# A change to a kernel

A Trainium2 kernel in raw Bass. Each change is traced through the code before it is run; then its result is given, and at the end why.

## The inputs

From the reference program:

~~~python
kernel_name = 'mk_gnn_resnorm_d2_gnn_r8_28f723'
~~~

The reference program's inputs, by name, type and shape:

~~~text
x: float32 [6250, 128]
src: int32 [100000]
dst: int32 [100000]
edge_weight: float32 [100000]
L0_gnn_W1: float32 [128, 128]
L0_gnn_b1: float32 [128]
L0_gnn_W2: float32 [256, 128]
L0_gnn_b2: float32 [128]
L0_gnn_W3: float32 [128, 128]
L0_gnn_b3: float32 [128]
L1_gnn_W: float32 [128, 128]
L1_gnn_b: float32 [128]
~~~

## The kernel

This version passes the check below. Parts that the changes do not touch are left out, as marked.

~~~python
import concourse.bass as bass
from concourse import mybir
from contextlib import ExitStack
P = 128
D = 128
N = 6250
E = 100000
H = -(-N // P)
NP = P * H
HX = -(-H // 4) * 4
GT = 4
GE = GT * P
TA = 2 * GT
PA = 98
T = PA * TA
EP = T * P
G = T // GT
# ... lines 18 to 31 stand in the diff
F32 = mybir.dt.float32
I32 = mybir.dt.int32
U8 = mybir.dt.uint8
U16 = mybir.dt.uint16
def gnn_kernel(nc, x, src, dst, edge_weight, W1, b1, W2, b2, W3, b3, WL, bL, out):
    ds = bass.ds
    IOA = bass.IndirectOffsetOnAxis
    with ExitStack() as ctx:
        def sb(name, shape, dt=F32):
            return ctx.enter_context(nc.sbuf_tensor(name, shape, dt))
        def psum(name, shape):
            return ctx.enter_context(nc.psum_tensor(name, shape, F32))
        def sem(name):
            return ctx.enter_context(nc.semaphore(name))
        def dram(name, shape, dt=F32):
            return nc.dram_tensor(name, shape, dt, kind="Internal").ap()
        q_tab = dram("q_tab", [NP, D])
        c_tab = dram("c_tab", [CROWS + NP, D])
# ... lines 50 to 56 stand in the diff
        ident = sb("ident", [P, P])
# ... lines 58 to 63 stand in the diff
        spare = sb("spare", [P, H])
        trash = sb("trash", [P, 1])
        zeros = sb("zeros", [P, CROWS * D // P // ZP])
        w1 = sb("w1", [P, D])
        w2 = sb("w2", [P, 2, D])
        wpq = sb("wpq", [P, 2, D])
        w3 = sb("w3", [P, D])
        wl = sb("wl", [P, D])
        wlT = sb("wlT", [P, D])
        bias = sb("bias", [P, 3])
        bl_bc = sb("bl_bc", [P, D])
        dst_i = sb("dst_i", [PA, EPA], I32)
        src_i = sb("src_i", [PA, EPA], I32)
        w_a = sb("w_a", [PA, EPA])
        dst_f = sb("dst_f", [PA, EPA])
        src_f = sb("src_f", [PA, EPA])
        prev_i = sb("prev_i", [PA, 1], I32)
        prev_f = sb("prev_f", [PA, 1])
        cont = sb("cont", [PA, EPA])
        cid = sb("cid", [PA, EPA])
        cid_off = sb("cid_off", [PA, 1])
        base_f = sb("base_f", [PA, TA])
        base_i = sb("base_i", [PA, TA], I32)
        rel = sb("rel", [PA, EPA])
        opens = rel
        rel_u8 = sb("rel_u8", [PA, EPA], U8)
# ... lines 90 to 104 stand in the diff
        res = q_sb
# ... lines 106 to 122 stand in the diff
        rstd = sb("rstd", [P, H])
        eps = sb("eps", [P, 1])
        src_idx = sb("src_idx", [P, UN, GT], I32)
        row_bc = sb("row_bc", [P, UN, 2 * GE], U8)
        win = sb("win", [P, UN, GT, D])
        qg = sb("qg", [P, UN, GT, D])
        oh = sb("oh", [P, 2, GE])
        junk = sb("junk", [P, GT, P])
        dup = sb("dup", [P, GT])
        move = sb("move", [P, GT])
        m1 = sb("m1", [P, 2, GE])
        m2 = sb("m2", [P, 2, GE])
        run = sb("run", [P, 2, GE])
# ... lines 136 to 141 stand in the diff
        s_ps = psum("s_ps", [P, 2, GE])
        by_col = lambda a: a[:, :, :].rearrange("p a (b d) -> p (a b) d", d=D)
# ... lines 144 to 163 stand in the diff
        idx_done = sem("idx_done")
        row_ld = [sem(f"row_ld{s}") for s in range(UN)]
        win_ld = [sem(f"win_ld{s}") for s in range(UN)]
        q_ld = [sem(f"q_ld{s}") for s in range(UN)]
        oh_done, m1_done, relu1, z_done, relu2, run_done, t_done, run_ev = map(
            sem, ("oh_done", "m1_done", "relu1", "z_done", "relu2", "run_done", "t_done", "run_ev"))
        run_st = [sem(f"run_st{s}") for s in range(UN)]
        dup_done, move_done = sem("dup_done"), sem("move_done")
        seg_ld = [sem(f"seg_ld{k}") for k in range(CH)]
        x1_sum, var_done, std_done, x1_done = map(sem, ("x1_sum", "var_done", "std_done", "x1_done"))
        res_done, res_st = sem("res_done"), sem("res_st")
        x1T_done, x1T_sb, y_done, y_sb, y_scat = map(sem, ("x1T_done", "x1T_sb", "y_done", "y_sb", "y_scat"))
        row2_ld = [sem(f"row2_ld{s}") for s in range(UN)]
        win2_ld = [sem(f"win2_ld{s}") for s in range(UN)]
        sel_done, mt_done, mt_ev, msg_done, msg_ev = map(sem, ("sel_done", "mt_done", "mt_ev", "msg_done", "msg_ev"))
        acc_add = [sem(f"acc_add{k}") for k in range(NACC)]
        acc_ld = [sem(f"acc_ld{k}") for k in range(len(acc_sb))]
        half_sum, other_half, acc_sum, var2_done, std2_done, out_done = map(
            sem, ("half_sum", "other_half", "acc_sum", "var2_done", "std2_done", "out_done"))
        out_st = [sem(f"out_st{k}") for k in range(len(acc_sb))]
# ... lines 184 to 187 left out
        def i_of(i, r):
            return i + r // UN
        def runs(i, r):
            return not isinstance(i, int) or 0 <= UN * i + r < G
# ... lines 192 to 239 stand in the diff
                    pool.wait_ge(m1_done, grp(i, r - UN) + 1)
                pool.sem_inc(pool_waited, 1)
                for j in range(GT):
                    pool.indirect_dma_start(qg[:, r, j, :], None, q_tab[:, :],
                                            IOA(ap=src_idx[:, r, j:j + 1], axis=0)).then_inc(q_ld[r], 16)
            for r in range(UN):
                gather(0, r)
            with pool.Fori(1, IT) as i:
# ... lines 248 to 251 left out
            for h in range(H):
                pool.indirect_dma_start(rows[:, h, :], None, seg_tab[:, :],
                                        IOA(ap=end_i[:, h:h + 1], axis=0)).then_inc(seg_ld[h // CH], 16)
            for h in range(H):
                if h % CH == 0:
                    pool.wait_ge(y_sb, h // CH + 1)
                pool.indirect_dma_start(c_tab[:, :], IOA(ap=crow_i[:, h:h + 1], axis=0), y[:, h, :], None).then_inc(y_scat, 16)
            pool.wait_ge(acc_zero, 16 * ZP * NACC)
            pool.wait_ge(res_st, 16 * CH)
            def scatter(i, r):
                pool.wait_ge(idx_done, G + 2 + grp(i, r) + 1)
                pool.wait_ge(msg_ev, grp(i, r) + 1)
                for j in range(GT):
# ... lines 265 to 267 left out
                    pool.indirect_dma_start(acc_tab[j][:, :], IOA(ap=src_idx[:, r, j:j + 1], axis=0), msg[:, r, j, :], None,
                                            compute_op=ALU.add).then_inc(acc_add[j], 16)
            for r in range(UN):
                scatter(0, r)
            with pool.Fori(1, IT) as i:
                for r in range(UN):
                    scatter(i, r)
            for c in range(CH):
                k = c % len(acc_sb)
                pool.wait_ge(acc_ld[k], 16 * NACC * (c // len(acc_sb) + 1))
                nc.gpsimd.tensor_tensor(acc_sb[k][:, 0:CH, :], acc_sb[k][:, 0:CH, :], acc_sb[k][:, CH:2 * CH, :], ALU.add).then_inc(half_sum, 1)
        @block.sync
        def _(sp):
            ev = lambda a: a[0:(PA - 1) * EPA].rearrange("(p j) -> p j", j=EPA)
            tail = lambda a: a[(PA - 1) * EPA:E].rearrange("(a j) -> a j", a=1)
            cut = 96
            sp.wait_ge(pads_set, 4)
            for a, sbuf, s in ((dst, dst_i, dst_ld), (src, src_i, src_ld), (edge_weight, w_a, w_ld)):
                sp.dma_start(sbuf[0:cut, :], ev(a)[0:cut, :]).then_inc(s, 16)
                sp.dma_start(sbuf[cut:PA - 1, :], ev(a)[cut:PA - 1, :]).then_inc(s, 16)
# ... lines 288 to 312 stand in the diff
            def windows(i, r, sems):
                sp.sem_inc(sp_waited, 1)
                _, bases = nc.values_load_multi_w_load_instructions(
                    base_row[0:1, ds(GT * grp(i, r), GT)], engines=bass.OrderedEngineSet([mybir.EngineType.SP]), min_val=0, max_val=NP,
                    skip_runtime_bounds_check_because="a count of segments opened before a tile is below the count of nodes")
                for j, base in enumerate(bases):
                    sp.dma_start(win[:, r, j, :], c_tab[ds(base, P), :]).then_inc(sems[r], 16)
            def load0(i, r):
# ... lines 321 to 323 left out
                sp.dma_start(row_bc[:, r, :], seg_row_tab.rearrange("g a e -> g (a e)")[ds(grp(i, r), 1), :].to_broadcast([P, 2 * GE])).then_inc(row_ld[r], 16)
# ... lines 325 to 329 left out
            with sp.Fori(1, IT) as i:
# ... lines 331 to 347 left out
            with sp.Fori(1, IT) as i:
                for r in range(UN):
                    load1(i, r)
            for k in range(NACC):
                sp.wait_ge(acc_add[k], 16 * G)
            for c in range(CH):
                s = c % len(acc_sb)
                if c >= len(acc_sb):
                    sp.wait_ge(out_st[s], 16 * outs(c - len(acc_sb)))
                for k in range(NACC):
                    sp.dma_start(acc_sb[s][:, k * CH:(k + 1) * CH, :], node(acc_tab[k][0:NP, :])[:, c * CH:(c + 1) * CH, :]).then_inc(acc_ld[s], 16)
            for k in range(len(acc_sb)):
                last = max(c for c in range(CH) if c % len(acc_sb) == k)
                sp.wait_ge(out_st[k], 16 * outs(last))
        @block.scalar
        def _(act):
            for sbuf, a in ((w1[:], W1), (w2[:], W2.rearrange("(k p) d -> p k d", p=P)), (w3[:], W3), (wl[:], WL),
                            (bias[:, 0:1], b1.rearrange("(p a) -> p a", a=1)), (bias[:, 1:2], b2.rearrange("(p a) -> p a", a=1)),
# ... lines 366 to 388 stand in the diff
                if old(i, r - 2):
                    act.wait_ge(z_done, grp(i, r - 2) + 1)
                nc.scalar.activation(m1[:, s, :], m1_ps[:, s, :], ACT.Relu, bias=bias[:, 1:2]).then_inc(relu1, 1)
            def relu_2(i, r):
# ... lines 393 to 396 left out
                nc.scalar.activation(m2[:, s, :], z_ps[:, s, :], ACT.Relu, bias=bias[:, 2:3]).then_inc(relu2, 1)
            def store(i, r):
# ... lines 399 to 401 left out
                nc.scalar.activation(run_e[:, r % UN, :, :], t_ps[:, r % 2, :].rearrange("p (t d) -> p t d", d=D), ACT.Copy).then_inc(run_ev, 1)
                act.wait_ge(run_ev, grp(i, r) + 1)
                act.dma_start(seg_tab.rearrange("(g t e) d -> g e t d", e=P, t=GT)[ds(grp(i, r), 1)].rearrange("a e t d -> (a e) t d"),
                              run_e[:, r % UN, :, :]).then_inc(run_st[r % UN], 16)
            def step0(i, r):
                for part, lag in ((relu_1, 0), (relu_2, 1), (store, 3)):
                    if runs(i, r - lag):
                        part(i, r - lag)
# ... lines 410 to 416 left out
            def root(c, var, done):
                act.wait_ge(var, c + 1)
                cols = slice(c * CH, (c + 1) * CH)
                nc.scalar.activation(std[:, cols], mv[:, cols, 1], ACT.Sqrt, bias=eps[:]).then_inc(done, 1)
            for c in range(CH + 2):
# ... lines 422 to 428 left out
                if c >= 2:
                    act.wait_ge(y_done, c - 1)
                    nc.scalar.activation(y[:, (c - 2) * CH:(c - 1) * CH, :], y_ps[c % 2][:, 0:CH, :], ACT.Copy).then_inc(y_sb, 1)
            def mix_ev(i, r):
# ... lines 433 to 436 left out
                nc.scalar.activation(m1[:, s, :], m1_ps[:, s, :], ACT.Copy).then_inc(mt_ev, 1)
            def message_ev(i, r):
# ... lines 439 to 443 left out
                nc.scalar.activation(msg[:, r % UN, :, :], z_ps[:, s, :].rearrange("p (t d) -> p t d", d=D), ACT.Copy).then_inc(msg_ev, 1)
# ... lines 445 to 448 left out
                    message_ev(i, r - 1)
            for r in range(UN):
                step1(0, r)
            with act.Fori(1, IT) as i:
# ... lines 453 to 472 stand in the diff
            def link(ins):
                chain[0] += 1
                ins.then_inc(dve_own, 1)
# ... lines 476 to 502 stand in the diff
            cidv = cid[:, :].rearrange("p (k e) -> p k e", e=P)
            V.tensor_copy(base_i[:], cidv[:, :, 0])
            link(V.tensor_copy(base_f[:], cidv[:, :, 0]))
# ... lines 506 to 548 stand in the diff
                s = r % 2
                dve.wait_ge(row_ld[r % UN], 16 * (i + 1))
                if old(i, r - 2):
                    dve.wait_ge(m1_done, grp(i, r - 2) + 1)
                V.tensor_scalar(oh[:, s, :], row_bc[:, r % UN, 0:GE], iota_p[:], None, ALU.is_equal).then_inc(oh_done, 1)
            def scan(i, r):
# ... lines 555 to 559 left out
                if old(i, r - 1):
                    dve.wait_ge(run_done, grp(i, r))
                    first = run[:, 1 - s, GE - 1:GE]
                V.tensor_tensor_scan(run[:, s, :], row_bc[:, r % UN, GE:2 * GE], m2[:, s, :], first, ALU.mult, ALU.max).then_inc(run_done, 1)
# ... lines 564 to 580 left out
            def moments(c, v, done):
                for h in range(CH):
                    last = V.bn_stats(part[:, h, :], v[:, h, :])
                link(last)
                for h in range(CH):
                    last = V.bn_aggr(mv[:, c * CH + h, :], part[:, h, :])
                last.then_inc(done, 1)
            def normalise(c, v, rooted, done):
                cols = slice(c * CH, (c + 1) * CH)
                dve.wait_ge(rooted, c + 1)
                link(V.reciprocal(rstd[:, cols], std[:, cols]))
                for h in range(CH):
                    n = c * CH + h
                    last = V.tensor_scalar(v[:, h, :], v[:, h, :], mv[:, n, 0:1], rstd[:, n:n + 1], ALU.subtract, ALU.mult)
                last.then_inc(done, 1)
            for c in range(CH + 1):
                if c < CH:
                    dve.wait_ge(seg_ld[c], 16 * CH)
                    for h in range(c * CH, (c + 1) * CH):
                        last = V.scalar_tensor_tensor(x1[:, h, :], rows[:, h, :], full[:, h:h + 1], x_sb[:, h, :], ALU.mult, ALU.add)
# ... lines 601 to 608 left out
            def selections(i, r):
# ... lines 610 to 617 left out
                for j in range(GT):
                    row, col = tile_src(j)
                    last = V.tensor_scalar(sel[:, s, j * P:(j + 1) * P], row, col, w_t[:, ds(GT * grp(i, r) + j, 1)], ALU.is_equal, ALU.mult)
# ... lines 621 to 623 left out
                for j in range(GT):
                    row, col = tile_src(j)
                    last = V.scalar_tensor_tensor(junk[:, j, :], row, col, before[:], ALU.is_equal, ALU.mult, accum_out=dup[:, j:j + 1])
                last.then_inc(dup_done, 1)
            def accumulator_rows(i, r):
# ... lines 629 to 634 left out
                V.tensor_tensor(src_idx[:, r, :], move[:], src_t[:, ds(GT * grp(i, r), GT)], ALU.add).then_inc(idx_done, 1)
# ... lines 636 to 640 left out
            with dve.Fori(1, IT) as i:
                for r in range(UN):
                    step1(i, r)
            for c in range(CH + 1):
                if c < CH:
                    k = c % len(acc_sb)
                    a = acc_sb[k]
                    dve.wait_ge(acc_ld[k], 16 * NACC * (c // len(acc_sb) + 1))
                    V.tensor_tensor(a[:, 2 * CH:3 * CH, :], a[:, 2 * CH:3 * CH, :], a[:, 3 * CH:4 * CH, :], ALU.add).then_inc(other_half, 1)
                    dve.wait_ge(half_sum, c + 1)
                    dve.wait_ge(other_half, c + 1)
                    V.tensor_tensor(a[:, 0:CH, :], a[:, 0:CH, :], a[:, 2 * CH:3 * CH, :], ALU.add).then_inc(acc_sum, 1)
                    dve.wait_ge(acc_sum, c + 1)
                    moments(c, a[:, 0:CH, :], var2_done)
                if c >= 1:
                    normalise(c - 1, acc_sb[(c - 1) % len(acc_sb)][:, 0:CH, :], std2_done, out_done)
# ... lines 657 to 698 stand in the diff
                pe.wait_ge(win_ld[r], 16 * GT * (i + 1))
                pe.wait_ge(oh_done, grp(i, r) + 1)
                if old(i, r - 2):
                    pe.wait_ge(relu1, grp(i, r - 2) + 1)
                for j in range(GT):
                    c = slice(j * P, (j + 1) * P)
                    mm(m1_ps[:, s, c], lhsT=qg[:, r, j, :], rhs=ident[:], start=True, stop=False)
                    last = mm(m1_ps[:, s, c], lhsT=win[:, r, j, :], rhs=oh[:, s, c], start=False, stop=True)
                last.then_inc(m1_done, 1)
            def second(i, r):
# ... lines 709 to 712 left out
                mm(z_ps[:, s, :], lhsT=w3[:], rhs=m1[:, s, :], start=True, stop=True).then_inc(z_done, 1)
            def by_edge(i, r):
# ... lines 715 to 718 left out
                for j in range(GT):
                    c = slice(j * P, (j + 1) * P)
                    last = nc.tensor.transpose(t_ps[:, s, c], run[:, s, c], ident[:])
                last.then_inc(t_done, 1)
            def step0(i, r):
                for part, lag in ((gathered, 0), (second, 1), (by_edge, 3)):
                    if runs(i, r - lag):
                        part(i, r - lag)
            for r in range(UN):
                step0(0, r)
            with pe.Fori(1, IT) as i:
                for r in range(UN):
# ... lines 731 to 736 stand in the diff
                    if c >= 2:
                        pe.wait_ge(x1T_sb, c - 1)
                    for h in range(CH):
                        last = nc.tensor.transpose(x1T_ps[c % 2][:, h, :], x1[:, c * CH + h, :], ident[:])
                    last.then_inc(x1T_done, 1)
                if c >= 1:
# ... lines 743 to 745 left out
                    for h in range(CH):
                        last = mm(y_ps[(c - 1) % 2][:, h, :], lhsT=x1T[(c - 1) % 2][:, h, :], rhs=wlT[:], start=True, stop=True)
                    last.then_inc(y_done, 1)
            def mix(i, r):
# ... lines 750 to 753 left out
                for j in range(GT):
                    c = slice(j * P, (j + 1) * P)
                    last = mm(m1_ps[:, s, c], lhsT=oh[:, s, c], rhs=sel[:, s, c], start=True, stop=True)
                last.then_inc(mt_done, 1)
            def message(i, r):
# ... lines 759 to 763 left out
                for j in range(GT):
                    c = slice(j * P, (j + 1) * P)
                    last = mm(z_ps[:, s, c], lhsT=m1[:, s, c], rhs=win[:, r % UN, j, :], start=True, stop=True)
# ... lines 767 to 794 left out
~~~

## The check

Each version is built for the chip and then run in the instruction-level simulator with its race detector on. The run must end, and the outputs must be finite and agree with the reference within bounds. A version can fail by a data race, a semaphore race, a deadlock, NaN or inf, wrong values, a read of memory that it has not written, or a refusal by the build. The simulator fills memory that was never written with NaN and refuses most reads of bytes that still belong to an earlier tile.

## Change 1, to the kernel above

~~~diff
--- before.py
+++ after.py
@@ -18,14 +18,17 @@
 UN = 4
 IT = G // UN
 EPA = TA * P
-LASTN = N - (P - 1) * H
+LASTN = N - (H - 1) * P
 LASTE = E - (PA - 1) * EPA
 CH = 7
+CN = CH * P
+XL = 16
 CROWS = NP + P
 NACC = GT
 ZP = 5
 EPS = 1e-5
-assert H == CH * CH and G % UN == 0 and 0 < LASTE <= EPA and 0 < LASTN <= H
+WEIGHTS, CONSTS = 8, 13
+assert H == CH * CH and G % UN == 0 and 0 < LASTE <= EPA and 0 < LASTN <= P
 ALU = mybir.AluOpType
 ACT = mybir.ActivationFunctionType
 AX_X = mybir.AxisListType.X
@@ -50,7 +53,6 @@
         seg_tab = dram("seg_tab", [EP, D])
         acc_tab = [dram(f"acc_tab{k}", [CROWS, D]) for k in range(NACC)]
         dst_tab = dram("dst_tab", [T, P])
-        last_tab = dram("last_tab", [1, T])
         base_tab = dram("base_tab", [1, T], I32)
         seg_row_tab = dram("seg_row_tab", [G, 2, GE], U8)
         src_row_tab = dram("src_row_tab", [G, GE], U16)
@@ -58,6 +60,10 @@
         before = sb("before", [P, P])
         after = sb("after", [P, P])
         shift = sb("shift", [P, P])
+        corner = sb("corner", [P, P])
+        ones = sb("ones", [P, P])
+        iota_n = sb("iota_n", [P, CN])
+        chunk_at = sb("chunk_at", [P, CH])
         iota_p = sb("iota_p", [P, 1])
         iota_f = sb("iota_f", [P, P])
         node_id = sb("node_id", [P, H])
@@ -90,15 +96,18 @@
         cont_u8 = sb("cont_u8", [PA, EPA], U8)
         src_u16 = sb("src_u16", [PA, EPA], U16)
         base_row = sb("base_row", [1, T], I32)
-        last_bc = sb("last_bc", [P, T])
+        lasts = sb("lasts", [PA, TA + 1])
+        prev_c = sb("prev_c", [PA, CH])
+        last_c = sb("last_c", [PA, CH])
         src_t = sb("src_t", [P, T])
         src_ti = sb("src_ti", [P, T + 2 * GT], I32)
         rel_t = sb("rel_t", [P, T])
         w_t = sb("w_t", [P, T])
         to_trash = sb("to_trash", [P, T])
         x_sb = sb("x_sb", [P, HX, D])
-        p_sb = sb("p_sb", [P, HX, D])
-        q_sb = sb("q_sb", [P, HX, D])
+        pq_cols = sb("pq_cols", [P, HX, 2, D])
+        p_sb = pq_cols[:, :, 0, :]
+        q_sb = pq_cols[:, :, 1, :]
         rows = q_sb
         x1 = p_sb
         y = x_sb
@@ -106,17 +115,17 @@
         acc_sb = [x_sb, q_sb, p_sb]
         tile_of = sb("tile_of", [P, H])
         tile_i = sb("tile_i", [P, H], I32)
-        start = sb("start", [P, H])
-        end = sb("end", [P, H])
+        tile_less = sb("tile_less", [P, 2, CH, TA])
+        tile_in = sb("tile_in", [P, H])
+        below = sb("below", [P, H])
+        start = sb("start", [P, H + 1])
         full = sb("full", [P, H])
         seg = sb("seg", [P, H])
-        seg_off = sb("seg_off", [P, 1])
+        col_full = sb("col_full", [P, H])
+        col_off = sb("col_off", [P, H])
         crow_i = sb("crow_i", [P, H], I32)
         end_i = sb("end_i", [P, H], I32)
         tmp_h = sb("tmp_h", [P, H])
-        tmp_t = sb("tmp_t", [P, T])
-        xT = sb("xT", [P, GE])
-        hT = sb("hT", [P, GE])
         part = sb("part", [P, CH, 6])
         mv = sb("mv", [P, H, 2])
         std = sb("std", [P, H])
@@ -136,6 +145,11 @@
         run_e = sb("run_e", [P, UN, GT, D])
         sel = m2
         msg = run_e
+        halves = lambda a: a[:, :, :, :].rearrange("p (s a) b d -> p s (a b d)", s=2)
+        above = halves(run_e)
+        node_oh = halves(win)
+        xT = oh
+        hT = qg[:, 0:2, :, :].rearrange("p a t d -> p a (t d)")
         m1_ps = psum("m1_ps", [P, 2, GE])
         z_ps = psum("z_ps", [P, 2, GE])
         t_ps = psum("t_ps", [P, 2, GE])
@@ -144,20 +158,26 @@
         x1T_ps = [by_col(m1_ps), by_col(t_ps)]
         y_ps = [by_col(z_ps), by_col(s_ps)]
         x1T = [by_col(m1), by_col(m2)]
+        edge_rows = [by_col(m1), by_col(m2), by_col(run)]
+        lasts_v = lambda c: s_ps[:, c % 2, 0:CH * (TA + 1)].rearrange("p (h k) -> p h k", k=TA + 1)
+        end_ps, in_col_ps, col_full_ps = s_ps[:, 1, 0:H], s_ps[:, 0, 0:H], s_ps[:, 0, H:2 * H]
+        pq_ps_v = t_ps[:, :, :].rearrange("p a (b k d) -> p a b k d", b=2, d=D)
         pads_set = sem("pads_set")
-        dst_ld, src_ld, w_ld, x_ld, wt_ld = map(sem, ("dst_ld", "src_ld", "w_ld", "x_ld", "wt_ld"))
+        dst_ld, src_ld, w_ld, wt_ld = map(sem, ("dst_ld", "src_ld", "w_ld", "wt_ld"))
+        x_ld = [sem(f"x_ld{k}") for k in range(-(-H // XL))]
         zeros_set, c_zero, acc_zero = map(sem, ("zeros_set", "c_zero", "acc_zero"))
         consts_a, consts = sem("consts_a"), sem("consts")
         dve_own, counted = sem("dve_own"), sem("counted")
         pool_waited, sp_waited = sem("pool_waited"), sem("sp_waited")
         opens_done, cid_sum = sem("opens_done"), sem("cid_sum")
         tabs_ready, dst_st, tabs_st = sem("tabs_ready"), sem("dst_st"), sem("tabs_st")
-        back_ld, base_ld = sem("back_ld"), sem("base_ld")
-        tr_in, tr_out, tr_copied = sem("tr_in"), sem("tr_out"), sem("tr_copied")
-        wpq_done, x_cols = sem("wpq_done"), sem("x_cols")
+        base_ld = sem("base_ld")
+        src_ready, tr_out, tr_copied = sem("src_ready"), sem("tr_out"), sem("tr_copied")
+        wpq_done, wlT_ps, wlT_done = sem("wpq_done"), sem("wlT_ps"), sem("wlT_done")
         xT_ps, xT_sb, hT_ps, hT_sb, pq_ps, pq_sb = map(sem, ("xT_ps", "xT_sb", "hT_ps", "hT_sb", "pq_ps", "pq_sb"))
         q_st = sem("q_st")
-        tile_found, tile_rows = sem("tile_found"), sem("tile_rows")
+        node_oh_done, lasts_ps, tile_found = sem("node_oh_done"), sem("lasts_ps"), sem("tile_found")
+        tile_rows = [sem(f"tile_rows{k}") for k in range(len(edge_rows))]
         start_done, start_next = sem("start_done"), sem("start_next")
         full_done, full_sum = sem("full_done"), sem("full_sum")
         node_rows, p_scat = sem("node_rows"), sem("p_scat")
@@ -192,48 +212,55 @@
         def old(i, r):
             return not isinstance(i, int) or UN * i + r >= 0
         def outs(c):
-            return sum(2 + (d * CH < LASTN) for d in range(c % len(acc_sb), c + 1, len(acc_sb)))
-        node = lambda a: a.rearrange("(p h) d -> p h d", p=P)
+            return sum(1 + (d == CH - 1) for d in range(c % len(acc_sb), c + 1, len(acc_sb)))
+        node = lambda a: a.rearrange("(h p) d -> p h d", p=P)
         block = ctx.enter_context(nc.Block())
         @block.gpsimd
         def _(pool):
-            nc.gpsimd.memset(zeros[:], 0.0).then_inc(zeros_set, 1)
+            nc.gpsimd.memset(ident[:], 0.0).then_inc(consts_a, 1)
+            nc.gpsimd.memset(shift[:], 0.0).then_inc(consts_a, 1)
+            nc.gpsimd.memset(corner[:], 0.0).then_inc(consts_a, 1)
+            nc.gpsimd.memset(ones[:], 1.0).then_inc(consts_a, 1)
             nc.gpsimd.memset(eps[:], EPS).then_inc(consts_a, 1)
-            nc.gpsimd.memset(ident[:], 0.0).then_inc(consts_a, 1)
-            nc.gpsimd.memset(before[:], 1.0).then_inc(consts_a, 1)
-            nc.gpsimd.memset(after[:], 1.0).then_inc(consts_a, 1)
-            nc.gpsimd.memset(shift[:], 0.0).then_inc(consts_a, 1)
             kw = dict(allow_small_or_imprecise_dtypes=True)
+            nc.gpsimd.iota(chunk_at[:], pattern=[[CN, CH]], base=0, channel_multiplier=0, **kw).then_inc(consts, 1)
+            nc.gpsimd.iota(iota_n[:], pattern=[[1, CN]], base=0, channel_multiplier=0, **kw).then_inc(consts, 1)
+            nc.gpsimd.iota(lasts[:, TA:TA + 1], pattern=[[0, 1]], base=0, channel_multiplier=TA, **kw).then_inc(consts, 1)
+            nc.gpsimd.iota(node_id[:], pattern=[[P, H]], base=0, channel_multiplier=1, **kw).then_inc(consts, 1)
+            nc.gpsimd.iota(spare[:], pattern=[[P, H]], base=CROWS, channel_multiplier=1, **kw).then_inc(consts, 1)
             nc.gpsimd.iota(iota_p[:], pattern=[[0, 1]], base=0, channel_multiplier=1, **kw).then_inc(consts, 1)
             nc.gpsimd.iota(iota_f[:], pattern=[[1, P]], base=0, channel_multiplier=0, **kw).then_inc(consts, 1)
-            nc.gpsimd.iota(node_id[:], pattern=[[1, H]], base=0, channel_multiplier=H, **kw).then_inc(consts, 1)
-            nc.gpsimd.iota(spare[:], pattern=[[1, H]], base=CROWS, channel_multiplier=H, **kw).then_inc(consts, 1)
             nc.gpsimd.iota(trash[:], pattern=[[0, 1]], base=NP, channel_multiplier=1, **kw).then_inc(consts, 1)
             pool.wait_ge(consts_a, 5)
             nc.gpsimd.affine_select(out=ident[:], in_=ident[:], compare_op=ALU.not_equal, fill=1.0, base=0,
                                     pattern=[[-1, P]], channel_multiplier=1).then_inc(consts, 1)
-            nc.gpsimd.affine_select(out=before[:], in_=before[:], compare_op=ALU.is_gt, fill=0.0, base=0,
+            nc.gpsimd.affine_select(out=before[:], in_=ones[:], compare_op=ALU.is_gt, fill=0.0, base=0,
                                     pattern=[[-1, P]], channel_multiplier=1).then_inc(consts, 1)
-            nc.gpsimd.affine_select(out=after[:], in_=after[:], compare_op=ALU.is_gt, fill=0.0, base=0,
+            nc.gpsimd.affine_select(out=after[:], in_=ones[:], compare_op=ALU.is_gt, fill=0.0, base=0,
                                     pattern=[[1, P]], channel_multiplier=-1).then_inc(consts, 1)
             nc.gpsimd.affine_select(out=shift[:], in_=shift[:], compare_op=ALU.not_equal, fill=1.0, base=-1,
                                     pattern=[[-1, P]], channel_multiplier=1).then_inc(consts, 1)
-            pool.wait_ge(x_ld, 48)
-            pool.wait_ge(pads_set, 6)
-            nc.gpsimd.tensor_copy(qg[:, 0, :, :], x_sb[:, 0:GT, :]).then_inc(x_cols, 1)
-            with pool.Fori(1, HX // GT) as g:
-                pool.wait_ge(xT_ps, g)
-                nc.gpsimd.tensor_copy(qg[:, 0, :, :], x_sb[:, ds(g * GT, GT), :]).then_inc(x_cols, 1)
-            pool.wait_ge(tile_found, 1)
+            nc.gpsimd.affine_select(out=corner[:], in_=corner[:], compare_op=ALU.not_equal, fill=1.0, base=1 - P,
+                                    pattern=[[1, P]], channel_multiplier=P).then_inc(consts, 1)
+            pool.wait_ge(wt_ld, 16 * WEIGHTS)
+            nc.gpsimd.tensor_tensor(wpq[:, 0, :], w2[:, 0, :], w2[:, 1, :], ALU.subtract).then_inc(wpq_done, 1)
+            nc.gpsimd.tensor_copy(wpq[:, 1, :], w2[:, 1, :]).then_inc(wpq_done, 1)
+            nc.gpsimd.memset(zeros[:], 0.0).then_inc(zeros_set, 1)
             pool.wait_ge(dst_st, 16)
-            pool.wait_ge(q_st, 16)
-            for h in range(H):
-                pool.indirect_dma_start(rows[:, h, :], None, dst_tab[:, :], IOA(ap=tile_i[:, h:h + 1], axis=0)).then_inc(tile_rows, 16)
+            for c in range(CH):
+                k = c % len(edge_rows)
+                pool.wait_ge(tile_found, c + 1)
+                if c >= len(edge_rows):
+                    pool.wait_ge(counted, c - len(edge_rows) + 1)
+                for h in range(CH):
+                    pool.indirect_dma_start(edge_rows[k][:, h, :], None, dst_tab[:, :],
+                                            IOA(ap=tile_i[:, c * CH + h:c * CH + h + 1], axis=0)).then_inc(tile_rows[k], 16)
             pool.wait_ge(node_rows, 1)
             pool.wait_ge(pq_sb, 2 * (HX // GT))
             pool.wait_ge(c_zero, 16 * ZP)
             for h in range(H):
                 pool.indirect_dma_start(c_tab[:, :], IOA(ap=crow_i[:, h:h + 1], axis=0), p_sb[:, h, :], None).then_inc(p_scat, 16)
+            pool.wait_ge(q_st, 16 * (HX // GT))
             def gather(i, r):
                 pool.wait_ge(idx_done, grp(i, r) + 1)
                 if old(i, r - UN):
@@ -288,25 +315,18 @@
                 sp.dma_start(sbuf[PA - 1:PA, 0:LASTE], tail(a)).then_inc(s, 16)
                 if a is dst:
                     sp.dma_start(prev_i[1:PA, :], ev(a)[:, EPA - 1:EPA], allow_slow_non_contiguous=True).then_inc(s, 16)
-            sp.wait_ge(pads_set, 6)
-            xv = x[0:(P - 1) * H, :].rearrange("(p h) d -> p h d", h=H)
-            sp.dma_start(x_sb[0:112, 0:H, :], xv[0:112, :, :]).then_inc(x_ld, 16)
-            sp.dma_start(x_sb[112:P - 1, 0:H, :], xv[112:P - 1, :, :]).then_inc(x_ld, 16)
-            sp.dma_start(x_sb[P - 1:P, 0:LASTN, :], x[(P - 1) * H:N, :].rearrange("(a h) d -> a h d", a=1)).then_inc(x_ld, 16)
             sp.wait_ge(tabs_ready, 1)
             sp.dma_start(dst_tab.rearrange("(p k) e -> p (k e)", p=PA), dst_f[:, :]).then_inc(dst_st, 16)
-            sp.dma_start(last_tab.rearrange("a (p k) -> p (a k)", p=PA),
-                         dst_f[:, :].rearrange("p (k e) -> p k e", e=P)[:, :, P - 1], allow_slow_non_contiguous=True).then_inc(back_ld, 16)
-            sp.wait_ge(back_ld, 16)
-            sp.dma_start(last_bc[:, :], last_tab.to_broadcast([P, T])).then_inc(back_ld, 16)
             sp.wait_ge(tabs_ready, 2)
             sp.dma_start(base_tab.rearrange("a (p k) -> p (a k)", p=PA), base_i[:, :], allow_slow_non_contiguous=True).then_inc(base_ld, 16)
             for a, sbuf in ((seg_row_tab[:, 0, :], rel_u8), (seg_row_tab[:, 1, :], cont_u8), (src_row_tab, src_u16)):
                 sp.dma_start(a.rearrange("(p q) e -> p q e", p=PA), sbuf[:, :].rearrange("p (q e) -> p q e", e=GE)).then_inc(tabs_st, 16)
             sp.wait_ge(base_ld, 16)
             sp.dma_start(base_row[:, :], base_tab[:, :]).then_inc(base_ld, 16)
-            sp.wait_ge(pq_sb, 2 * (HX // GT))
-            sp.dma_start(node(q_tab), q_sb[:, 0:H, :]).then_inc(q_st, 16)
+            for k in range(HX // GT):
+                sp.wait_ge(pq_sb, 2 * k + 2)
+                b = min(H, (k + 1) * GT)
+                sp.dma_start(node(q_tab[k * GT * P:b * P, :]), q_sb[:, k * GT:b, :]).then_inc(q_st, 16)
             sp.wait_ge(tabs_st, 48)
             sp.wait_ge(base_ld, 32)
             sp.wait_ge(p_scat, 16 * H)
@@ -366,23 +386,36 @@
                             (bias[:, 2:3], b3.rearrange("(p a) -> p a", a=1)),
                             (bl_bc[:], bL.rearrange("(a d) -> a d", a=1).to_broadcast([P, D]))):
                 act.dma_start(sbuf, a).then_inc(wt_ld, 16)
+            for k in range(len(x_ld) - 1):
+                act.dma_start(x_sb[:, k * XL:(k + 1) * XL, :], node(x[k * XL * P:(k + 1) * XL * P, :])).then_inc(x_ld[k], 16)
+            act.wait_ge(pads_set, 5)
+            act.dma_start(x_sb[0:LASTN, H - 1, :], x[(H - 1) * P:N, :]).then_inc(x_ld[-1], 16)
+            act.wait_ge(wt_ld, 16 * WEIGHTS)
+            def xT_copy(k):
+                act.wait_ge(xT_ps, k + 1)
+                if k >= 2:
+                    act.wait_ge(hT_ps, k - 1)
+                nc.scalar.activation(xT[:, k % 2, :], m1_ps[:, k % 2, :], ACT.Copy).then_inc(xT_sb, 1)
+            def hT_bias(k):
+                act.wait_ge(hT_ps, k + 1)
+                if k >= 2:
+                    act.wait_ge(pq_ps, 2 * (k - 1))
+                nc.scalar.activation(hT[:, k % 2, :], z_ps[:, k % 2, :], ACT.Identity, bias=bias[:, 0:1]).then_inc(hT_sb, 1)
+            def pq_copy(k):
+                for a in range(2):
+                    act.wait_ge(pq_ps, 2 * k + a + 1)
+                    nc.scalar.activation(pq_cols[:, k * GT + 2 * a:k * GT + 2 * a + 2, :, :], pq_ps_v[:, a], ACT.Copy).then_inc(pq_sb, 1)
+            for k in range(HX // GT + 2):
+                for part, lag in ((xT_copy, 0), (hT_bias, 1), (pq_copy, 2)):
+                    if 0 <= k - lag < HX // GT:
+                        part(k - lag)
             act.wait_ge(zeros_set, 1)
             for tab, s in [(c_tab, c_zero)] + [(a, acc_zero) for a in acc_tab]:
                 v = tab[0:CROWS, :].rearrange("(p a r) d -> a p (r d)", p=P, a=ZP)
                 for a in range(ZP):
                     act.dma_start(v[a], zeros[:, :]).then_inc(s, 16)
-            act.wait_ge(tr_out, 1)
-            nc.scalar.activation(wlT[:], s_ps[:, 1, 0:D], ACT.Copy).then_inc(tr_copied, 1)
-            act.wait_ge(wt_ld, 16 * 8)
-            with act.Fori(0, HX // GT) as g:
-                act.wait_ge(xT_ps, g + 1)
-                nc.scalar.activation(xT[:], m1_ps[:, 0, :], ACT.Copy).then_inc(xT_sb, 1)
-                act.wait_ge(hT_ps, g + 1)
-                nc.scalar.activation(hT[:], z_ps[:, 0, :], ACT.Identity, bias=bias[:, 0:1]).then_inc(hT_sb, 1)
-                act.wait_ge(pq_ps, g + 1)
-                pq = t_ps[:, :, :].rearrange("p a (b f) -> p (a b) f", f=2 * D)
-                nc.scalar.activation(p_sb[:, ds(g * GT, GT), :], pq[:, :, 0:D], ACT.Copy).then_inc(pq_sb, 1)
-                nc.scalar.activation(q_sb[:, ds(g * GT, GT), :], pq[:, :, D:2 * D], ACT.Copy).then_inc(pq_sb, 1)
+            act.wait_ge(wlT_ps, 1)
+            nc.scalar.activation(wlT[:], s_ps[:, 0, 0:D], ACT.Copy).then_inc(wlT_done, 1)
             def relu_1(i, r):
                 s = r % 2
                 act.wait_ge(m1_done, grp(i, r) + 1)
@@ -453,20 +486,17 @@
                 for r in range(UN):
                     step1(i, r)
             step1(IT, 0)
-            xv = out[0:(P - 1) * H, :].rearrange("(p h) d -> p h d", h=H)
             for c in range(CH + 1):
                 if c < CH:
                     root(c, var2_done, std2_done)
                 if c >= 1:
                     act.wait_ge(out_done, c)
-                    a, b = (c - 1) * CH, c * CH
                     s = (c - 1) % len(acc_sb)
-                    act.dma_start(xv[0:112, a:b, :], acc_sb[s][0:112, 0:CH, :]).then_inc(out_st[s], 16)
-                    act.dma_start(xv[112:P - 1, a:b, :], acc_sb[s][112:P - 1, 0:CH, :]).then_inc(out_st[s], 16)
-                    n = min(b, LASTN) - a
-                    if n > 0:
-                        act.dma_start(out[(P - 1) * H + a:(P - 1) * H + a + n, :].rearrange("(a h) d -> a h d", a=1),
-                                      acc_sb[s][P - 1:P, 0:n, :]).then_inc(out_st[s], 16)
+                    w = CH - (c == CH)
+                    a = (c - 1) * CN
+                    act.dma_start(node(out[a:a + w * P, :]), acc_sb[s][:, 0:w, :]).then_inc(out_st[s], 16)
+                    if c == CH:
+                        act.dma_start(out[a + w * P:N, :], acc_sb[s][0:LASTN, w, :]).then_inc(out_st[s], 16)
         @block.vector
         def _(dve):
             chain = [0]
@@ -476,27 +506,49 @@
                 dve.wait_ge(dve_own, chain[0])
             V = nc.vector
             V.memset(prev_i[:], -1).then_inc(pads_set, 1)
-            V.memset(dst_i[:], N).then_inc(pads_set, 1)
-            V.memset(src_i[:], N).then_inc(pads_set, 1)
-            V.memset(w_a[:], 0.0).then_inc(pads_set, 1)
-            V.memset(x_sb[:, H:HX, :], 0.0).then_inc(pads_set, 1)
-            V.memset(x_sb[96:P, LASTN:H, :], 0.0).then_inc(pads_set, 1)
-            link(V.memset(src_ti[:, T:], 0))
+            V.memset(dst_i[96:PA, :], N).then_inc(pads_set, 1)
+            V.memset(src_i[96:PA, :], N).then_inc(pads_set, 1)
+            V.memset(w_a[96:PA, :], 0.0).then_inc(pads_set, 1)
+            V.memset(x_sb[:, H - 1:HX, :], 0.0).then_inc(pads_set, 1)
+            V.memset(src_ti[:, T:], 0)
+            link(V.memset(start[:, H:H + 1], 0.0))
             dve.wait_ge(dst_ld, 64)
             V.tensor_copy(dst_f[:], dst_i[:]).then_inc(tabs_ready, 1)
             dve.wait_ge(tabs_ready, 1)
             link(V.tensor_copy(prev_f[:], prev_i[:]))
+            dve.wait_ge(consts, CONSTS)
+            V.tensor_copy(lasts[:, 0:TA], dst_f[:, :].rearrange("p (k e) -> p k e", e=P)[:, :, P - 1])
+            V.tensor_scalar(prev_c[:], chunk_at[0:PA, :], -1.0, prev_f[:], ALU.mult, ALU.add)
+            link(V.tensor_scalar(last_c[:], chunk_at[0:PA, :], -1.0, dst_f[:, EPA - 1:EPA], ALU.mult, ALU.add))
+            def node_partition(c):
+                s = c % 2
+                if c >= 2:
+                    dve.wait_ge(lasts_ps, c - 1)
+                link(V.tensor_scalar(above[0:PA, s, 0:CN], iota_n[0:PA, :], prev_c[:, c:c + 1], None, ALU.is_gt))
+                V.scalar_tensor_tensor(node_oh[0:PA, s, 0:CN], iota_n[0:PA, :], last_c[:, c:c + 1], above[0:PA, s, 0:CN],
+                                       ALU.is_le, ALU.mult).then_inc(node_oh_done, 1)
+            def node_tile(c):
+                cols = slice(c * CH, (c + 1) * CH)
+                less = tile_less[:, c % 2, :, :]
+                dve.wait_ge(lasts_ps, c + 1)
+                found = lasts_v(c)
+                link(V.tensor_tensor(less, found[:, :, 0:TA], node_id[:, cols].unsqueeze(2).to_broadcast([P, CH, TA]), ALU.is_lt))
+                link(V.tensor_reduce(tile_in[:, cols], less, axis=AX_X, op=ALU.add))
+                link(V.tensor_tensor(tile_of[:, cols], tile_in[:, cols], found[:, :, TA], ALU.add))
+                V.tensor_copy(tile_i[:, cols], tile_of[:, cols]).then_inc(tile_found, 1)
+            for c in range(CH + 1):
+                if c < CH:
+                    node_partition(c)
+                if c >= 1:
+                    node_tile(c - 1)
             V.tensor_tensor(cont[:, 1:], dst_f[:, 1:], dst_f[:, :EPA - 1], ALU.is_equal)
             link(V.tensor_tensor(cont[:, 0:1], dst_f[:, 0:1], prev_f[:], ALU.is_equal))
             V.tensor_copy(cont_u8[:], cont[:])
             link(V.tensor_scalar(opens[:], cont[:], -1.0, 1.0, ALU.mult, ALU.add))
             V.tensor_tensor_scan(cid[:], opens[:], opens[:], 0.0, ALU.add, ALU.max).then_inc(opens_done, 1)
             dve.wait_ge(src_ld, 48)
-            V.tensor_copy(src_f[:], src_i[:]).then_inc(tr_in, 1)
+            V.tensor_copy(src_f[:], src_i[:]).then_inc(src_ready, 1)
             V.tensor_copy(src_u16[:], src_i[:])
-            dve.wait_ge(wt_ld, 16 * 8)
-            V.tensor_tensor(wpq[:, 0, :], w2[:, 0, :], w2[:, 1, :], ALU.subtract)
-            V.tensor_copy(wpq[:, 1, :], w2[:, 1, :]).then_inc(wpq_done, 1)
             dve.wait_ge(cid_sum, 1)
             link(V.tensor_scalar(cid_off[:], s_ps[0:PA, 0, 0:1], -1.0, None, ALU.add))
             link(V.tensor_scalar(cid[:], cid[:], cid_off[:], None, ALU.add))
@@ -506,43 +558,43 @@
             link(V.tensor_tensor(rel[:, :].rearrange("p (k e) -> p k e", e=P), cidv,
                                  base_f[:, :].unsqueeze(2).to_broadcast([PA, TA, P]), ALU.subtract))
             V.tensor_copy(rel_u8[:], rel[:]).then_inc(tabs_ready, 1)
-            V.tensor_copy(tmp_h[:, 0:1], iota_p[:]).then_inc(tr_in, 1)
-            tv = lambda a: a.rearrange("p (q k) -> p k q", k=TA)
-            pv = s_ps[:, :, :].rearrange("p a (b q) -> p (a b) q", q=P)[:, 0:TA, 0:PA]
-            dve.wait_ge(tr_out, 2)
-            V.tensor_copy(tv(src_t[:, :]), pv)
-            link(V.tensor_copy(tv(src_ti[:, 0:T]), pv))
-            V.tensor_scalar(to_trash[:], src_t[:], -1.0, trash[:], ALU.mult, ALU.add)
-            V.tensor_copy(tmp_h[:, 0:1], iota_p[:]).then_inc(tr_copied, 1)
-            dve.wait_ge(tr_out, 3)
-            V.tensor_copy(tv(w_t[:, :]), pv).then_inc(tr_copied, 1)
-            dve.wait_ge(tr_out, 4)
-            V.tensor_copy(tv(rel_t[:, :]), pv).then_inc(tr_copied, 1)
-            dve.wait_ge(back_ld, 32)
-            dve.wait_ge(consts, 9)
-            with dve.Fori(0, H) as h:
-                V.tensor_scalar(tmp_t[:], last_bc[:], node_id[:, ds(h, 1)], None, ALU.is_lt, ALU.add,
-                                accum_out=tile_of[:, ds(h, 1)]).then_inc(counted, 1)
-                dve.wait_ge(counted, h + 1)
-            link(V.tensor_scalar(tile_of[:], tile_of[:], float(T - 1), None, ALU.min))
-            V.tensor_copy(tile_i[:], tile_of[:]).then_inc(tile_found, 1)
-            dve.wait_ge(tile_rows, 16 * H)
-            link(V.tensor_tensor(rows[:, 0:H, :], rows[:, 0:H, :], node_id[:, :].unsqueeze(2).to_broadcast([P, H, P]), ALU.is_lt))
-            link(V.tensor_reduce(start[:], rows[:, 0:H, :], axis=AX_X, op=ALU.add))
-            V.scalar_tensor_tensor(start[:], tile_of[:], float(P), start[:], ALU.mult, ALU.add).then_inc(start_done, 1)
+            for c in range(CH):
+                k = c % len(edge_rows)
+                dve.wait_ge(tile_rows[k], 16 * CH * (c // len(edge_rows) + 1))
+                if c >= 2:
+                    dve.wait_ge(counted, c - 1)
+                for h in range(CH):
+                    n = c * CH + h
+                    last = V.tensor_scalar(above[:, c % 2, h * P:(h + 1) * P], edge_rows[k][:, h, :], node_id[:, n:n + 1], None,
+                                           ALU.is_lt, ALU.add, accum_out=below[:, n:n + 1])
+                last.then_inc(counted, 1)
+            dve.wait_ge(counted, CH)
+            V.scalar_tensor_tensor(start[:, 0:H], tile_of[:], float(P), below[:], ALU.mult, ALU.add).then_inc(start_done, 1)
             dve.wait_ge(start_next, 1)
-            V.tensor_copy(end[:, 0:H - 1], start[:, 1:H])
-            link(V.tensor_copy(end[:, H - 1:H], s_ps[:, 1, 0:1]))
-            link(V.tensor_tensor(full[:], end[:], start[:], ALU.is_gt))
-            V.tensor_tensor_scan(seg[:], full[:], full[:], 0.0, ALU.add, ALU.max).then_inc(full_done, 1)
-            link(V.tensor_scalar(tmp_h[:], end[:], -1.0, 0.0, ALU.add, ALU.max))
+            V.tensor_tensor(full[:], end_ps, start[:, 0:H], ALU.is_gt).then_inc(full_done, 1)
+            link(V.tensor_scalar(tmp_h[:], end_ps, -1.0, 0.0, ALU.add, ALU.max))
             V.tensor_copy(end_i[:], tmp_h[:])
             dve.wait_ge(full_sum, 1)
-            link(V.tensor_scalar(seg_off[:], s_ps[:, 1, 1:2], -1.0, None, ALU.add))
-            link(V.scalar_tensor_tensor(seg[:], seg[:], seg_off[:], spare[:], ALU.add, ALU.subtract))
+            link(V.tensor_copy(col_full[:], col_full_ps))
+            link(V.tensor_tensor_scan(col_off[:], col_full[:], col_full[:], 0.0, ALU.add, ALU.max))
+            link(V.tensor_tensor(col_off[:], col_off[:], col_full[:], ALU.subtract))
+            link(V.tensor_tensor(seg[:], in_col_ps, col_off[:], ALU.add))
+            link(V.tensor_tensor(seg[:], seg[:], spare[:], ALU.subtract))
             link(V.tensor_tensor(seg[:], seg[:], full[:], ALU.mult))
             link(V.tensor_tensor(seg[:], seg[:], spare[:], ALU.add))
             V.tensor_copy(crow_i[:], seg[:]).then_inc(node_rows, 1)
+            def by_tile(n, outs):
+                for a in range(2):
+                    dve.wait_ge(tr_out, 2 * n + a + 1)
+                    for o in outs:
+                        last = V.tensor_copy(o.rearrange("p (q k) -> p k q", k=TA)[:, 4 * a:4 * a + 4, :],
+                                             s_ps[:, 0, :].rearrange("p (b q) -> p b q", q=P)[:, :, 0:PA])
+                    last.then_inc(tr_copied, 1)
+            by_tile(0, [src_t[:, :], src_ti[:, 0:T]])
+            dve.wait_ge(tr_copied, 2)
+            V.tensor_scalar(to_trash[:], src_t[:], -1.0, trash[:], ALU.mult, ALU.add)
+            by_tile(1, [w_t[:, :]])
+            by_tile(2, [rel_t[:, :]])
             def indices(i, r):
                 V.tensor_copy(src_idx[:, r % UN, :], src_ti[:, ds(GT * grp(i, r), GT)]).then_inc(idx_done, 1)
             def one_hot(i, r):
@@ -657,42 +709,66 @@
         @block.tensor
         def _(pe):
             mm = nc.tensor.matmul
-            pe.wait_ge(consts, 9)
-            pe.wait_ge(wt_ld, 16 * 8)
-            nc.tensor.transpose(s_ps[:, 1, 0:D], wl[:], ident[:]).then_inc(tr_out, 1)
-            pe.wait_ge(opens_done, 1)
-            mm(s_ps[0:PA, 0, 0:1], lhsT=after[0:PA, 0:PA], rhs=cid[:, EPA - 1:EPA], start=True, stop=True).then_inc(cid_sum, 1)
-            def by_tile(a, n):
-                for k in range(TA):
-                    last = nc.tensor.transpose(s_ps[:, k // 4, (k % 4) * P:(k % 4) * P + PA], a[:, k * P:(k + 1) * P], ident[0:PA, 0:PA])
-                last.then_inc(tr_out, 1)
-            pe.wait_ge(tr_in, 2)
-            pe.wait_ge(tr_copied, 1)
-            by_tile(src_f, 1)
+            pe.wait_ge(consts, CONSTS)
+            def node_lasts(c):
+                pe.wait_ge(node_oh_done, c + 1)
+                if c >= 2:
+                    pe.wait_ge(tile_found, c - 1)
+                for h in range(CH):
+                    last = mm(lasts_v(c)[:, h, :], lhsT=node_oh[0:PA, c % 2, h * P:(h + 1) * P], rhs=lasts[:], start=True, stop=True)
+                last.then_inc(lasts_ps, 1)
+            def x_transposed(k):
+                if k * GT % XL == 0:
+                    pe.wait_ge(x_ld[k * GT // XL], 16)
+                if k >= 2:
+                    pe.wait_ge(xT_sb, k - 1)
+                for j in range(GT):
+                    last = nc.tensor.transpose(m1_ps[:, k % 2, j * P:(j + 1) * P], x_sb[:, k * GT + j, :], ident[:])
+                last.then_inc(xT_ps, 1)
+            def hidden(k):
+                pe.wait_ge(xT_sb, k + 1)
+                if k >= 2:
+                    pe.wait_ge(hT_sb, k - 1)
+                mm(z_ps[:, k % 2, :], lhsT=w1[:], rhs=xT[:, k % 2, :], start=True, stop=True).then_inc(hT_ps, 1)
+            def p_and_q(k):
+                pe.wait_ge(hT_sb, k + 1)
+                for a in range(2):
+                    if k >= 1:
+                        pe.wait_ge(pq_sb, 2 * k + a - 1)
+                    for j in range(2):
+                        last = mm(pq_ps_v[:, a, j], lhsT=hT[:, k % 2, (2 * a + j) * P:(2 * a + j + 1) * P], rhs=wpq[:, :, :],
+                                  start=True, stop=True)
+                    last.then_inc(pq_ps, 1)
+            pe.wait_ge(wpq_done, 2)
+            for k in range(HX // GT + 2):
+                if k < CH:
+                    node_lasts(k)
+                if k == CH:
+                    pe.wait_ge(opens_done, 1)
+                    pe.wait_ge(tile_found, CH)
+                    mm(s_ps[0:PA, 0, 0:1], lhsT=after[0:PA, 0:PA], rhs=cid[:, EPA - 1:EPA], start=True, stop=True).then_inc(cid_sum, 1)
+                for part, lag in ((x_transposed, 0), (hidden, 1), (p_and_q, 2)):
+                    if 0 <= k - lag < HX // GT:
+                        part(k - lag)
+            pe.wait_ge(start_done, 1)
+            mm(end_ps, lhsT=shift[:], rhs=start[:, 0:H], start=True, stop=False)
+            mm(end_ps, lhsT=corner[:], rhs=start[:, 1:H + 1], start=False, stop=True).then_inc(start_next, 1)
+            pe.wait_ge(full_done, 1)
+            mm(in_col_ps, lhsT=after[:], rhs=full[:], start=True, stop=True)
+            mm(col_full_ps, lhsT=ones[:], rhs=full[:], start=True, stop=True).then_inc(full_sum, 1)
+            pe.wait_ge(src_ready, 1)
+            pe.wait_ge(tabs_ready, 2)
             pe.wait_ge(w_ld, 48)
-            pe.wait_ge(tr_copied, 2)
-            by_tile(w_a, 2)
-            pe.wait_ge(tr_copied, 3)
-            by_tile(rel, 3)
-            pe.wait_ge(wpq_done, 1)
-            pq = t_ps[:, :, :].rearrange("p a (b f) -> p (a b) f", f=2 * D)
-            with pe.Fori(0, HX // GT) as g:
-                pe.wait_ge(x_cols, g + 1)
-                for j in range(GT):
-                    last = nc.tensor.transpose(m1_ps[:, 0, j * P:(j + 1) * P], qg[:, 0, j, :], ident[:])
-                last.then_inc(xT_ps, 1)
-                pe.wait_ge(xT_sb, g + 1)
-                mm(z_ps[:, 0, :], lhsT=w1[:], rhs=xT[:], start=True, stop=True).then_inc(hT_ps, 1)
-                pe.wait_ge(hT_sb, g + 1)
-                for j in range(GT):
-                    last = mm(pq[:, j, :], lhsT=hT[:, j * P:(j + 1) * P], rhs=wpq[:, :, :].rearrange("p a d -> p (a d)"), start=True, stop=True)
-                last.then_inc(pq_ps, 1)
-                pe.wait_ge(pq_sb, 2 * g + 2)
-            pe.wait_ge(start_done, 1)
-            pe.wait_ge(tr_copied, 4)
-            mm(s_ps[:, 1, 0:1], lhsT=shift[:], rhs=start[:, 0:1], start=True, stop=True).then_inc(start_next, 1)
-            pe.wait_ge(full_done, 1)
-            mm(s_ps[:, 1, 1:2], lhsT=after[:], rhs=seg[:, H - 1:H], start=True, stop=True).then_inc(full_sum, 1)
+            pe.wait_ge(node_rows, 1)
+            for n, a in enumerate((src_f, w_a, rel)):
+                for b in range(2):
+                    if 2 * n + b > 0:
+                        pe.wait_ge(tr_copied, 2 * n + b)
+                    for k in range(4):
+                        last = nc.tensor.transpose(s_ps[:, 0, k * P:k * P + PA], a[:, (4 * b + k) * P:(4 * b + k + 1) * P], ident[0:PA, 0:PA])
+                    last.then_inc(tr_out, 1)
+            pe.wait_ge(tr_copied, 6)
+            nc.tensor.transpose(s_ps[:, 0, 0:D], wl[:], ident[:]).then_inc(wlT_ps, 1)
             def gathered(i, r):
                 s = r % 2
                 pe.wait_ge(q_ld[r], 16 * GT * (i + 1))
@@ -731,6 +807,7 @@
                     step0(i, r)
             for r in range(3):
                 step0(IT, r)
+            pe.wait_ge(wlT_done, 1)
             for c in range(CH + 1):
                 if c < CH:
                     pe.wait_ge(x1_done, c + 1)
~~~

### Trace

1. Hunks in order.
- Constants: node n = h·128 + p; `LASTN` = 6250 − 6144 = 106, `CN` = 896, `XL` = 16, `CONSTS` = 13.
- `last_tab` goes; new tiles `corner`, `ones`, `iota_n`, `chunk_at`, `lasts`, `prev_c`, `last_c`; `p_sb` and `q_sb` interleave in `pq_cols`.
- Aliases: `above` on `run_e`, `node_oh` on `win`, `xT` on `oh`, `hT` on `qg`, `edge_rows` on `m1`, `m2`, `run`; new views of `s_ps` and `t_ps`.
- Semaphores: four `x_ld`, three `tile_rows`, `src_ready`, `wlT_*`, `lasts_ps`.
- Pool: constants, `wpq`, chunked row gather, `q_st` wait.
- SP: 13 `q_tab` stores.
- Act: x loads, pipelined copies, zeroing moved, new output stores.
- DVE: partial pads, node search, counting, `by_tile`.
- PE: `node_lasts`, pipelined P/Q, shift plus corner, transposes, `wlT_done` wait.

2. Do the counts agree? `consts` takes 8 iotas + 5 selects = 13, `consts_a` 5 memsets, `pads_set` 5. SP's wait for 4 covers `prev_i`, `dst_i`, `src_i`, `w_a`. Act's wait for 5 covers the memset of `x_sb[:, 48:52]`. The loads for k = 0..2 fill columns 0..47, clear of it. The tail fills column 48 on `x_ld[3]`, awaited at k = 12 (48 % 16 = 0). `dst_ld` is 4 × 16 = 64. `q_st` is 13 × 16 = 208, the last store covering columns 48:49. `outs(6)` sums d = 0, 3, 6 as 1 + 1 + 2 = 4, matching two DMAs at c = 7 on slot 0.

3. Are the partial pads enough? Partitions 0..96 are fully loaded. Partition 97 gets `LASTE` = 100000 − 99328 = 672 of 1024 elements, and `[96:PA]` covers the rest. `lasts` columns 0..7 come from DVE before a `link`, and column 8 from the iota under `consts`. All are written before first read.

4. Is the node search right? `node_oh` selects the partition with prev < n ≤ last; partition 0 has prev = −1, partition 97 ends in 6250. Nodes up to 6250 match exactly one partition. The matmul returns its 8 tile-lasts and 8·partition, so `tile_in` ≤ 7 and `tile_of` ≤ 783, which replaces the removed `min`. Nodes 6251..6271 match none: found is all zeros, `tile_of` = 8, in range but with `start` = 1024 + 128 = 1152.

5. Do those padded nodes disturb `full`? Node 6249 ends at start[6250] = 100000. Node 6250 gets end 1152 < 100000, so `full` = 0. Nodes 6251..6270 have end = start. For 6271 both `shift` and `corner` give 0, the latter from `start[:, H]`. Their `end_i` is 1151 or 0, valid rows that `full` masks. The select for `shift` has p − f − 1 = 0, so out[f] = start[f+1]. For `corner`, 128p + f − 127 = 0 only at p = 0, f = 127, giving start[0, h+1]. `seg` is the count of full nodes above in the column plus the exclusive column prefix, the zero-based segment number.

6. Do `s_ps` banks collide during the search? `lasts_v(c)` takes 63 columns of bank c % 2. PE at c waits `tile_found` ≥ c−1, after DVE's last read of c−2. DVE runs partition(0), partition(1), tile(0), partition(2), and so on. partition(c) needs `lasts_ps` ≥ c−1, which needs only `node_oh_done` ≥ c−1 and tile(c−4), all earlier, so no cycle forms. The `cid_sum` matmul at k = 7 waits `tile_found` ≥ 7 before writing bank 0. DVE reads one PSUM input per instruction.

7. After the search? `end_ps` (bank 1) follows `start_done`, which follows the linked `cid_off` read and tile(5). `full` signals `full_done`, then DVE reads `end_ps` in bank 1 while PE writes bank 0: different banks. `col_full_ps` has `start=True` in the bank of `in_col_ps`. The Trainium skill (PSUM — Partial Sum Buffer) states that this clears bits, not data, and nothing accumulates there afterwards. The `by_tile` transposes wait `node_rows`, then `tr_copied` ≥ 2n+b; the `wl` transpose waits for 6. `s_ps` is reused as `x1T`/`y_ps` only after `wlT_done`.

8. Is the P/Q pipeline closed? `x_transposed(k)` waits `xT_sb` ≥ k−1, the copy of the same bank. `xT_copy(k)` waits `hT_ps` ≥ k−1; `hidden(k)` waits `hT_sb` ≥ k−1; `hT_bias(k)` waits `pq_ps` ≥ 2(k−1), both halves of group k−2. `p_and_q` at k = 1, a = 0 waits 1, a = 1 waits 2; at k = 12 it waits 23 and 24, each the previous copy of that bank. Each matmul writes 256 columns, two per bank. `w1` is covered through `wpq_done` ≥ 2, which follows `wt_ld` ≥ 128.

9. Are the `edge_rows` gathers ordered? Chunk 3 reuses slot 0 after `counted` ≥ 1; chunk 6 after `counted` ≥ 4. DVE waits `tile_rows[0]` for 112, 224, 336. The next batch on a slot issues only after the count that followed the earlier wait, so no wait is met by mixed increments. `above` slot c % 2 is rewritten after `counted` ≥ c−1. Its first rewrite follows reads by `node_partition`, closed by later links. `dve.wait_ge(counted, CH)` guards `below`.

10. Do aliases hand over to the main loop? `win` loads follow `p_scat`, hence `node_rows`, long after `node_lasts`. `qg` gathers follow `pq_sb` ≥ 26, after every `hT` read. `oh` is written by `one_hot(0, 0)` after DVE's `tr_out` waits; those transposes follow all `pq_ps` matmuls in PE order, and the Trainium skill (TensorE) states that matmuls complete in program order. Act's `xT` writes were waited on by those matmuls. `m1`, `m2`, `run`, `run_e` are written downstream of gathers that follow `node_rows`. `rows` (= `q_sb`) is regathered after `q_st` ≥ 208.

11. Does interleaving break `acc_sb`? `q_sb` and `p_sb` use disjoint 512-byte runs, so slots 1 and 2 share no bytes. `to_trash` waits `tr_copied` ≥ 2 but has no increment of its own. Its reader is left out. The later `tr_copied` increments come back to DVE through PE's `tr_copied` waits and DVE's `tr_out` waits, and the start of the DVE loop is left out.

12. Deadlock through the moved zeroing? Act issues it after the pipeline and `zeros_set`; Pool needs `c_zero` = 80 only before the scatter. Act then waits `wlT_ps`, which needs `node_rows` and `by_tile`, none depending on Act's later work. Pool's gather needs `dst_st` and `tile_found`, both reachable.

13. Space per partition: added `corner` 512, `ones` 512, `iota_n` 3584, `tile_less` 448 and about 900 small, near 5950 bytes. Removed `last_bc` 3136, `tmp_t` 3136, `xT` 2048, `hT` 2048, over 10368 bytes. The total shrinks.

14. No fault follows from the printed lines. The riskiest new access is the repeated reuse of `s_ps` bank 0, closed in turn by `pe.wait_ge(tile_found, CH)`, `pe.wait_ge(node_rows, 1)` and the `tr_copied` waits. Remaining doubt lies in the unseen reader of `to_trash`, a possible race, and in new strided operands at build. The version should pass.

Verdict before the run: it passes the check (chance of passing: 72 in 100).

### Result

The version passed the check.

## Why change 1 passed

A near version failed with a data race:

~~~text
PsumBankConflict: PSUM bank conflict (core 0): DVE READ(s_ps) and the earlier PE WRITE(s_ps) both use PSUM bank 7, partitions 0-31, and nothing orders them: the earlier instruction is PE instruction #18 and engine DVE is only synchronized with PE instructions through #7.
Prior Instruction I-3429 :  PE Matmult out=[dt.float32@s_ps_set+629:[[1024, 128], [1, 9]]] in=[dt.float32@lasts_set:[[9, 98], [1, 9]], dt.float32@win_set+1792:[[2048, 98], [1, 128]]] start_tensor_calc=True stop_tensor_calc=True tile_size=(128, 128) tile_position=(0, 0)  update:S[lasts_ps]++1
[cut]
~~~

From that version to this one:

~~~diff
--- before.py
+++ after.py
@@ -160,6 +160,6 @@
         x1T = [by_col(m1), by_col(m2)]
         edge_rows = [by_col(m1), by_col(m2), by_col(run)]
-        lasts_v = lambda c: s_ps[:, 1, c * CH * (TA + 1):(c + 1) * CH * (TA + 1)].rearrange("p (h k) -> p h k", k=TA + 1)
-        in_col_ps, col_full_ps, end_ps = (s_ps[:, 1, a:a + H] for a in (0, 64, H * (TA + 1)))
+        lasts_v = lambda c: s_ps[:, c % 2, 0:CH * (TA + 1)].rearrange("p (h k) -> p h k", k=TA + 1)
+        end_ps, in_col_ps, col_full_ps = s_ps[:, 1, 0:H], s_ps[:, 0, 0:H], s_ps[:, 0, H:2 * H]
         pq_ps_v = t_ps[:, :, :].rearrange("p a (b k d) -> p a b k d", b=2, d=D)
         pads_set = sem("pads_set")
@@ -713,4 +713,6 @@
             def node_lasts(c):
                 pe.wait_ge(node_oh_done, c + 1)
+                if c >= 2:
+                    pe.wait_ge(tile_found, c - 1)
                 for h in range(CH):
                     last = mm(lasts_v(c)[:, h, :], lhsT=node_oh[0:PA, c % 2, h * P:(h + 1) * P], rhs=lasts[:], start=True, stop=True)
@@ -744,4 +746,5 @@
                 if k == CH:
                     pe.wait_ge(opens_done, 1)
+                    pe.wait_ge(tile_found, CH)
                     mm(s_ps[0:PA, 0, 0:1], lhsT=after[0:PA, 0:PA], rhs=cid[:, EPA - 1:EPA], start=True, stop=True).then_inc(cid_sum, 1)
                 for part, lag in ((x_transposed, 0), (hidden, 1), (p_and_q, 2)):
@@ -757,4 +760,5 @@
             pe.wait_ge(tabs_ready, 2)
             pe.wait_ge(w_ld, 48)
+            pe.wait_ge(node_rows, 1)
             for n, a in enumerate((src_f, w_a, rel)):
                 for b in range(2):
~~~

The weakest place is the node search in `s_ps`, where PE writes chunk c+1 while DVE reads chunk c. The rule comes from the Trainium skill (PSUM — Partial Sum Buffer): two engines on one bank × quadrant collide even at disjoint columns. The message enforces the same rule.

The near version put every chunk in `s_ps[:, 1, ...]`. The matmul I-3429 writes offset 629 = 512 + 63 + 54 and reads `win_set+1792` = 1024 + 768, so it is chunk 1, h = 6. It is PE #18: 7 matmuls, 4 transposes, 7 matmuls. DVE is synchronized through #7, the end of chunk 0, which is `lasts_ps` ≥ 1. The message is cut, but the only DVE reads of `s_ps` before the wait for `lasts_ps` ≥ 2 are those of `found` in `node_tile(0)`: columns 0..62 against 117..125 of one bank.

Here `s_ps[:, c % 2, 0:CH * (TA + 1)]` puts chunks 0 and 1 in different banks. Chunk c reuses the bank of chunk c−2 only after `pe.wait_ge(tile_found, c - 1)`. That increment follows the linked read of `found[:, :, TA]`. Removing this wait alone: not run. By the skill page the near version could collide on a chip. The simulator pass settles nothing about the chip.

The trace in hindsight. Step 6 decided it: bank c % 2 plus the `tile_found` ≥ c−1 wait.

Step 6 is false in "needs only `node_oh_done` ≥ c−1 and tile(c−4)". `node_lasts` also sits behind `wpq_done` ≥ 2 and the `x_ld`, `xT_sb`, `hT_sb` and `pq_sb` waits in PE's queue. These need from DVE only `pads_set`, so there is still no cycle.

Step 7 is false in "`s_ps` is reused as `x1T`/`y_ps`". `s_ps` backs only `y_ps[1]`; `x1T` is on `m1` and `m2`.

Step 11 rested on left-out lines (the reader of `to_trash`). The run reported no race there, and the build accepted the strided operands.

To carry over. When PE fills a PSUM tensor chunk by chunk while DVE reads earlier chunks, check the bank of each chunk, not its columns. Chunks in flight together that share a quadrant need different banks, and PE must be ordered after the last read, here by a wait, before it reuses one.
